# A change to a kernel

A Trainium2 kernel in raw Bass. Each change is traced through the code before it is run; then its result is given, and at the end why.

## The inputs

From the reference program:

~~~python
kernel_name = 'mk_gps_d1_gnn_r8_6ba634'
~~~

The reference program's inputs, by name, type and shape:

~~~text
x: float32 [6250, 256]
src: int32 [200000]
dst: int32 [200000]
L0_gnn_W_l: float32 [256, 256]
L0_gnn_b_l: float32 [256]
L0_gnn_W_r: float32 [256, 256]
L0_gnn_W_ln: float32 [256, 256]
L0_mix_w_qkv: float32 [256, 768]
L0_mix_b_qkv: float32 [768]
L0_mix_kln_g: float32 [32]
L0_mix_kln_b: float32 [32]
L0_mix_vln_g: float32 [32]
L0_mix_vln_b: float32 [32]
L0_mix_w1: float32 [256, 256]
L0_mix_b1: float32 [256]
L0_mix_w2: float32 [256, 256]
L0_mix_b2: float32 [256]
L0_ffn_Wr: float32 [256, 8]
L0_ffn_W1s: float32 [256, 1024]
L0_ffn_b1s: float32 [1024]
L0_ffn_W2s: float32 [1024, 256]
L0_ffn_b2s: float32 [256]
L0_ffn_W1p: float32 [8, 256, 1024]
L0_ffn_b1p: float32 [8, 1024]
L0_ffn_W2p: float32 [8, 1024, 256]
L0_ffn_b2p: float32 [8, 256]
~~~

## The kernel

This version passes the check below. Parts that the changes do not touch are left out, as marked.

~~~python
import concourse.bass as bass
from concourse import mybir
from contextlib import ExitStack
F32 = mybir.dt.float32
I16 = mybir.dt.int16
I32 = mybir.dt.int32
U32 = mybir.dt.uint32
ALU = mybir.AluOpType
ACT = mybir.ActivationFunctionType
AX = mybir.AxisListType.X
RMAX = bass.bass_isa.ReduceOp.max
IND = bass.IndirectOffsetOnAxis
ds = bass.ds
P = 128
NODES, D = 6250, 256
EDGES = 200000
NT = -(-NODES // P)
NP = NT * P
KD = D // P
U = 7
RING = 4
KT = 7
KI = -(-NT // KT)
NKV = NT
SLOT = ((0, 1), (2, 3), (4, 5), (6,))
# ... lines 26 to 31 stand in the diff
KF = F // P
E, TOPK = 8, 2
AHEAD = 2
PADROWS = NP + P
AREA = NP + P
SLOTS = E * AREA + P
BOTH = 2 * P
LAG = -(-(E * (BOTH - 1) + 1) // (TOPK * P))
PICK = LAG + 1
FIRST = PICK + 1
# ... lines 42 to 52 left out
Q = 4
WIN = P // Q
PARTS = [tuple(u for u in (2 * j, 2 * j + 1) if u < U) for j in range(Q)]
BEYOND = 64
def node_steps(eng, p_r, begin, step, plain, flush=None):
    touched = eng.alloc_register("touched")
    eng.reg_mov(p_r, 0)
    def both(edges):
        with eng.If_lt(p_r, 1):
            step(0, edges, second=False)
        with eng.Else():
            step(eng.snap(p_r, min_val=1, max_val=NT - 1), edges)
        eng.reg_add(p_r, p_r, 1)
    with eng.Fori(KI, NI) as it:
        edges = begin(it)
# ... lines 68 to 72 left out
    if flush is not None:
        flush()
    p = eng.snap(p_r, min_val=0, max_val=NT - 1)
# ... lines 76 to 78 left out
class Word:
    def __init__(self, eng, row, most, name="word"):
        self.eng, self.row, self.most = eng, row, most
        self.word = eng.alloc_register(name)
    def look_up(self, it):
        self.eng.reg_mov(self.word, self.eng.value_load(self.row[:, ds(NI - it, 1)], min_val=0, max_val=self.most))
    def now(self):
        return self.eng.snap(self.word, min_val=0, max_val=self.most)
class Own:
    def __init__(self, eng, sem, ready):
        self.eng, self.sem, self.ready = eng, sem, ready
        self.done = eng.alloc_register("own_done")
        eng.reg_mov(self.done, 0)
    def mark(self, ins):
        ins.then_inc(self.sem, 1)
        self.eng.reg_add(self.done, self.done, 1)
# ... lines 95 to 97 left out
    def step(self, ins, constant_wait=False):
        ins.then_inc(self.sem, 1)
        self.eng.reg_add(self.done, self.done, 1)
# ... lines 101 to 103 left out
def gps_layer(nc, x, idx, dst, wl, bl, wr, wln, wkv, bkv, wq, bq, kvg, kvb, w1, b1, w2, b2, wrt,
# ... lines 105 to 107 left out
    with ctx:
        def sb(name, shape, dt=F32):
            return ctx.enter_context(nc.sbuf_tensor(name, shape, dt))
# ... lines 111 to 146 left out
        region = sb("region", [P, NT * D + RING * U * RW])
        x_s = region[:, 0:NT * D].rearrange("p (t d) -> p t d", d=D)
        ring = [region[:, NT * D + b * U * RW:][:, 0:U * RW].rearrange("p (u d) -> p u d", d=RW) for b in range(RING)]
        at = 0
        w1p_s, w2p_s = [], []
        for h in range(2):
            w1p_s.append(region[:, at:at + KD * F].rearrange("p (k f) -> p k f", f=F))
            w2p_s.append(region[:, at + KD * F:at + 2 * KD * F].rearrange("p (j d) -> p j d", d=D))
            at += 2 * KD * F
        hid2_s = region[:, at:at + 2 * F].rearrange("p (j t) -> p j t", t=BOTH)
        at += 2 * F
        b2p_s = region[:, at:at + E * D].rearrange("p (e d) -> p e d", d=D)
        b1p_s = region[:, at + E * D:at + E * (D + KF)].rearrange("p (e j) -> p e j", j=KF)
        assert at + E * (D + KF) <= NT * D
        late = sb("late", [P, NT * RW])
        agg_s = late[:, :].rearrange("p (t d) -> p t d", d=RW)
        dst_s = sb("dst_s", [P, (NG + 2) * U], I16)
        row_s = sb("row_s", [P, (NG + 2) * U], mybir.dt.uint8)
# ... lines 165 to 171 stand in the diff
        part_s = sb("part_s", [P, RW])
        NS = NG + 2
        span_s = sb("span_s", [1, 2 * NS], I32)
        word_s = sb("word_s", [1, 3, NI + 1], I32)
        hot_flat = onehot[:, :, :].rearrange("p a b -> p (a b)")
        tile_i = hot_flat[:, 0:2 * NS].bitcast(I32)
        node_i = hot_flat[:, 2 * NS:3 * NS].bitcast(I32)
        xg_s, yg_s, gb2_s = ([late[:, (2 * i + h) * RW:][:, 0:RW] for h in range(2)] for i in range(3))
        yg_s, gb2_s = ([a[:, 0:D] for a in b] for b in (yg_s, gb2_s))
        tick_s = [late[0:1, 6 * RW + h * KF:][:, 0:KF] for h in range(4)]
        pad_s = late[:, 7 * RW:8 * RW]
        stok_s = [sb(f"stok_s{h}", [P, 1], I32) for h in range(2)]
# ... lines 184 to 188 left out
        stok2_s = sb("stok2_s", [P, 2], I32)
        next2_s = sb("next2_s", [P, 2], I32)
        gate2_s = sb("gate2_s", [P, 2])
        pick_s = sb("pick_s", [1, 2], I32)
        pad_i = sb("pad_i", [1, E], I32)
# ... lines 194 to 198 left out
        dst32_s = flat[:, 0:(NG + 2) * U].bitcast(I32)
        rel_s = flat[:, 0:(NG + 2) * U]
# ... lines 201 to 206 left out
        list_rows = down_flat[0:1, 2 * Q * NS:2 * Q * NS + 4 * NI]
# ... lines 208 to 237 left out
        posi_s = sb("posi_s", [P, TOPK], I32)
# ... lines 239 to 242 left out
        tabi_s = late[0:1, tab_at + 4 * LIST:tab_at + 7 * LIST].bitcast(I32).rearrange("p (a b) -> p a b", b=LIST)
        bkv_s = act_s[0:1, :, :].rearrange("p a b -> p (a b)")
        nti_s = sb("nti_s", [1, 2, E], I32)
# ... lines 246 to 252 left out
        p_y = pb("p_y", [P, 2, D])
        p_kv = [(p_a[:, :, :].rearrange("p a b -> p (a b)"), p_c[:, :, :].rearrange("p a b -> p (a b)"),
                 p_h[0][:, :, :].rearrange("p a b -> p (a b)"), p_h[1][:, :, :].rearrange("p a b -> p (a b)"))[i % 4]
                for i in range(NT)]
        p_win, p_place = p_agg0[:, 0:RW], p_agg1[:, 0:RW]
        p_mix, p_gnn = (p_a[:, i:i + 2, :].rearrange("p a b -> p (a b)") for i in (0, 2))
        HALF = KF // 2
        up_bank = (p_h[0], p_h[1], p_a)
        h_wide = [up_bank[j // 2 % 3][:, j % 2 * 2:j % 2 * 2 + 2, :].rearrange("p a b -> p (a b)") for j in range(KF)]
        h_one = [p_h[j // HALF][:, j % HALF, :] for j in range(KF)]
# ... lines 263 to 269 stand in the diff
            pick taken rows rin rb dt dtc dh dgl dy dyg dw1 dw2
            bp w1p0 w1p1 w2p0 w2p1 pads tok0 tok1 bias0 bias1 xg0 xg1 yt ytc yh ygl yy yg0 yg1 scat""".split()
        S = {n: sem(f"s_{n}") for n in names}
        s_row = [sem(f"s_row{b}") for b in range(RING)]
        block = ctx.enter_context(nc.Block())
        def rows(ap, t, n=P):
# ... lines 276 to 281 stand in the diff
                 (wkv_s[:, :, :], wkv), (bkv_s[:, :], bkv)]
        loads_late = [(triu_s[:, :], triu), (eoff_s[:, :], eoff), (wl_s[:, :, :], wl),
                      (wr_s[:, :, :], wr), (wln_s[:, :, :], wln), (bl_s[:, :], bl),
                      (wq_s[:, :, :], wq), (bq_s[:, :], bq), (kvg_s[:, :], kvg),
                      (kvb_s[:, :], kvb), (w1_s[:, :, :], w1), (b1_s[:, :], b1), (w2_s[:, :, :], w2),
                      (b2_s[:, :], b2), (wrt_s[:, :, :], wrt), (b1s_s[:, :], b1s),
                      (b2s_s[:, :], b2s), (hmask_s[:, :, :], hmask)]
        for i, of in enumerate((kvg, kvb)):
            for r in range(P // HC):
                loads_late.append((kcol_s[r * HC:(r + 1) * HC, i:i + 1], of[0:1, 0:HC].rearrange("o d -> d o")))
        WLATE = 16 * len(loads_late)
        WTS = 16 * len(loads)
        @block.sync
        def _(sp):
            for c in range(NT // XCH):
                sp.dma_start(x_s[:, c * XCH:(c + 1) * XCH, :],
                             x[c * XCH * P:(c + 1) * XCH * P, :].rearrange("(t p) d -> p t d", p=P)
# ... lines 299 to 312 stand in the diff
            sp.dma_start(out[NP:NP + P // 2, :], zero_s[0:P // 2, :]).then_inc(S["ost"], 16)
            sp.wait_ge(S["xnst"], 16 * (NT // XCH))
            for to, of in loads_late:
                sp.dma_start(to, of).then_inc(S["wlate"], 16)
            sp.wait_ge(S["span"], 2)
            sp.wait_ge(S["rel"], 1)
# ... lines 319 to 326 stand in the diff
            e_r, o_r, picks = (sp.alloc_register(n) for n in ("expert", "first_row", "picks"))
            for r in (e_r, o_r, picks):
                sp.reg_mov(r, 0)
            unpicked, unpaired = sp.alloc_register("unpicked"), sp.alloc_register("unpaired")
            sp.reg_mov(unpicked, PICK - 1)
            sp.reg_mov(unpaired, FIRST - 1)
            def look_up_pick():
                sp.reg_add(picks, picks, 1)
                sp.wait_ge(S["const"], 3)
                sp.wait_ge(S["pick"], picks)
                sp.reg_mov(e_r, sp.value_load(pick_s[0:1, 0:1], min_val=0, max_val=E - 1))
                sp.reg_mov(o_r, sp.value_load(pick_s[0:1, 1:2], min_val=0, max_val=SLOTS - BOTH))
                sp.sem_inc(S["taken"], 1)
            def load_pair(p):
                e = sp.snap(e_r, min_val=0, max_val=E - 1)
                o = sp.snap(o_r, min_val=0, max_val=SLOTS - BOTH)
                d = sp.snap(picks, min_val=1, max_val=PAIRS)
# ... lines 344 to 347 left out
                sp.dma_start(rows2_s[:, :, :], slot_d[ds(o, BOTH), :].rearrange("(h p) w -> p h w", p=P)
                             ).then_inc(S["rows"], 16)
                sp.wait_ge(S["dh"], d * KF)
                sp.dma_start(w1p_s[0], w1p[ds(e, 1), :, :].squeeze(0).rearrange("(k p) f -> p k f", p=P)
                             ).then_inc(S["dw1"], 16)
                sp.wait_ge(S["dy"], d)
                sp.dma_start(w2p_s[0], w2p[ds(e, 1), :, :].squeeze(0).rearrange("(j p) d -> p j d", p=P)
                             ).then_inc(S["dw2"], 16)
            def step(p, edges, first=True, second=True):
                t, done = at_tile(p), p * -1 + NT
                if first:
                    sp.wait_ge(S["x2"], p + 1)
                    sp.dma_start(xr_s[:, :], rows(x, t)).then_inc(S["xr"], 16)
                    sp.dma_start(xnr_s[:, :], rows(xn_d, t)).then_inc(S["xnr"], 16)
                if edges is not None:
                    plain(edges)
                if second and first:
                    if not isinstance(p, int):
                        with sp.If_lt(unpicked, p_r):
                            look_up_pick()
                            load_pair(p)
# ... lines 369 to 382 stand in the diff
            p_r = sp.alloc_register("tile")
            node_steps(sp, p_r, lambda it: (it, word.now() >> RING), step, plain)
            flag, turned = sp.alloc_register("flag"), sp.alloc_register("turned")
            def load_weights(h, s):
                e = sp.value_load(tabi_s[0:1, 0, ds(s, 1)], min_val=0, max_val=E - 1)
                return (lambda: sp.dma_start(w1p_s[1 - h], w1p[ds(e, 1), :, :].squeeze(0).rearrange("(k p) f -> p k f", p=P)
                                             ).then_inc(S[f"w1p{h}"], 16),
                        lambda: sp.dma_start(w2p_s[1 - h], w2p[ds(e, 1), :, :].squeeze(0).rearrange("(j p) d -> p j d", p=P)
                                             ).then_inc(S[f"w2p{h}"], 16))
            def load_rows(h, s):
                o = sp.value_load(tabi_s[0:1, 1, ds(s, 1)], min_val=0, max_val=SLOTS - P)
                sp.dma_start(xg_s[h], slot_d[ds(o, P), :]).then_inc(S[f"xg{h}"], 16)
            sp.wait_ge(S["padi"], 1)
            for e in range(E):
                o = sp.value_load(pad_i[0:1, e:e + 1], min_val=0, max_val=SLOTS - P)
                sp.dma_start(slot_d[ds(o, P), :], pad_s).then_inc(S["pads"], 16)
# ... lines 399 to 411 left out
            sp.dma_start(rows(out, 0), o_s[:, :]).then_inc(S["ost"], 16)
            with sp.Fori(0, STEPS // 2) as it:
                for h in range(2):
                    s = 2 * it + h
                    o = sp.value_load(tabi_s[0:1, 1, ds(s + AHEAD, 1)], min_val=0, max_val=SLOTS - P)
                    same = sp.value_load(tabi_s[0:1, 2, ds(s + AHEAD, 1)], min_val=0, max_val=1)
                    sp.reg_mov(turned, sp.snap(s + 1))
                    sp.wait_ge(S[f"tok{h}"], it + 1)
                    sp.wait_ge(S["yt"], turned)
                    sp.dma_start(xg_s[h], slot_d[ds(o, P), :]).then_inc(S[f"xg{h}"], 16)
# ... lines 422 to 438 left out
        def _(pool):
# ... lines 440 to 442 left out
            for b in range(RING):
                last = nc.gpsimd.memset(ring[b][:, :, D:RW], 1.0)
            last.then_inc(S["const"], 1)
            pool.wait_ge(S["const"], 3)
            for i in (2, 3):
                pool.dma_start(out[NP + i * P // 4:NP + (i + 1) * P // 4, :], zero_s[0:P // 4, :]
                               ).then_inc(S["scat"], 16)
                pool.dma_start(slot_d[SLOTS - P + i:SLOTS - P + i + 1, 0:D], zero_s[0:1, :]).then_inc(S["sc"], 16)
            pool.wait_ge(S["ext"], 1)
# ... lines 452 to 474 stand in the diff
                word.look_up(edges[0] + 1)
                plain(edges)
            def scatter_slots():
                pool.wait_ge(S["const"], 3)
                pool.wait_ge(S["pay"], turn)
                for k in range(TOPK):
                    pool.indirect_dma_start(out=slot_d, out_offset=IND(ap=posi_s[:, k:k + 1], axis=0),
                                            in_=xfp_s[:, k, :], in_offset=None).then_inc(S["sc"], 16)
            def add_pair(h):
# ... lines 484 to 487 left out
                pool.indirect_dma_start(out=out, out_offset=IND(ap=stok2_s[:, h:h + 1], axis=0),
                                        in_=yg2_s[:, h, :], in_offset=None, compute_op=ALU.add).then_inc(S["scat"], 16)
            def step(p, edges, first=True, second=True):
                if edges is not None:
                    word.look_up(edges[0] + 1)
                for b in range(RING):
                    if edges is not None:
                        gather_edges(b)
                    if b == 1 and second:
                        with pool.If_lt(unpaired, turn):
                            pool.reg_add(pairs, pairs, 1)
                            pool.reg_add(stored, stored, 16)
                            add_pair(0)
                    if b == 2 and second:
                        with pool.If_lt(one, turn):
                            scatter_slots()
# ... lines 504 to 511 stand in the diff
            one = pool.alloc_register("one")
            pool.reg_mov(one, 1)
            pool.wait_ge(S["span"], 2)
            word = Word(pool, word_s[0:1, 0, :], WIDE * NT - 1)
            word.look_up(KI)
            unpaired, pairs, pairs32, stored = (pool.alloc_register(n) for n in ("unpaired", "pairs", "pairs32", "stored"))
            pool.reg_mov(unpaired, FIRST)
            pool.reg_mov(pairs, 1)
            pool.reg_mov(pairs32, 32)
            pool.reg_mov(stored, 16 * (FIRST - 2))
            p_r = pool.alloc_register("tile")
            node_steps(pool, p_r, lambda it: (it, word.now() >> RING), step, next_edges)
            scatter_slots()
            pool.wait_ge(S["ost"], 16 * NT + 16)
            pool.reg_add(pairs, pairs, 1)
# ... lines 527 to 529 left out
            turn2 = pool.alloc_register("turn2")
            pool.reg_mov(turn2, 2)
            done16 = pool.alloc_register("done16")
            pool.reg_mov(done16, 32 * (PAIRS + 1))
            with pool.Fori(0, STEPS // 2) as it:
                for h in range(2):
# ... lines 536 to 538 left out
                    pool.indirect_dma_start(out=out, out_offset=IND(ap=stok_s[h][:, 0:1], axis=0),
                                            in_=yg_s[h][:, :], in_offset=None, compute_op=ALU.add
                                            ).then_inc(S["scat"], 16)
                    pool.reg_add(done16, done16, 16)
                pool.reg_add(turn2, turn2, 1)
            pool.wait_ge(S["scat"], 32 * (PAIRS + 1) + 16 * STEPS)
        @block.scalar
        def _(act):
# ... lines 547 to 588 left out
            act.wait_ge(S["wlate"], WLATE)
            act.wait_ge(S["bqk"], 1)
            nc.scalar.activation(c_s[:, 0:2], p_h[1][:, 0, 0:2], ACT.Copy).then_inc(S["bqc"], 1)
            for n in ("tc", "relu", "g1"):
                act.sem_inc(S[n], 1)
            act.sem_inc(S["gl"], KF)
            act.sem_inc(S["xfp"], 1)
            pairs, unpaired = act.alloc_register("pairs"), act.alloc_register("unpaired")
            act.reg_mov(pairs, 0)
            act.reg_mov(unpaired, FIRST - 1)
            unturned = act.alloc_register("unturned")
            act.reg_mov(unturned, FIRST - 2)
            def pair(at, between):
                act.reg_add(pairs, pairs, 1)
                k = act.snap(pairs, min_val=1, max_val=PAIRS)
                act.wait_ge(S["rb"], k)
                for j in range(KF):
                    if j == at:
# ... lines 607 to 611 left out
            def copy_pair():
                act.wait_ge(S["dt"], act.snap(pairs, min_val=0, max_val=PAIRS - 1) + 2)
                nc.scalar.activation(xgt_s[:, :, :].rearrange("p k t -> p (k t)"), p_t[:, :, :].rearrange("p a b -> p (a b)"),
                                     ACT.Copy).then_inc(S["dtc"], 1)
            def step(p, edges, first=True, second=True):
# ... lines 617 to 636 left out
                if second:
                    if not isinstance(p, int):
# ... lines 639 to 665 left out
                if edges is not None:
                    word.look_up(edges[0] + 1)
                if second and first:
                    exps()
                if first and not isinstance(p, int):
# ... lines 671 to 676 left out
            word = Word(act, word_s[0:1, 0, :], WIDE * NT - 1)
            word.look_up(KI)
            p_r = act.alloc_register("tile")
            node_steps(act, p_r, lambda it: (it, word.now() >> RING), step, lambda edges: word.look_up(edges[0] + 1))
# ... lines 681 to 696 left out
        def _(dve):
            V = nc.vector
            own = Own(dve, S["own_dve"], (S["const"], 3))
            for n in ("x2", "o", "pos", "pay", "rin", "taken", "dyg"):
                dve.sem_inc(S[n], 1)
            def layer_norm(c):
# ... lines 703 to 709 left out
                V.tensor_scalar(ve_s[:, 0:XCH], mv_s[:, :, 1:2].squeeze(2), EPS, None, ALU.add).then_inc(S["ve"], 1)
                dve.wait_ge(S["sd"], c + 1)
                own.step(V.reciprocal(rs_s[:, 0:XCH], sd_s[:, 0:XCH]))
                V.scalar_tensor_tensor(out=nb_s[:, :], in0=mv_s[:, :, 0:1].squeeze(2), scalar=-1.0, in1=rs_s[:, 0:XCH],
# ... lines 714 to 718 left out
            by_group = dst_s[:, :].rearrange("p (g u) -> p g u", u=U)
            paired, single = by_group[:, :, 0:U - 1].rearrange("p g (j r) -> p g j r", r=2), by_group[:, :, U - 1:U]
            def extents():
                dve.wait_ge(S["dstin"], 16)
                def pads_first(to):
                    V.tensor_copy(to[:, 0:2 * U], dst32_s[:, NG * U:])
                    return V.tensor_copy(to[:, 2 * U:], dst32_s[:, 0:NG * U])
                own.step(pads_first(dst_s))
                most, least = (ext_s[:, i * Q * NS:(i + 1) * Q * NS].rearrange("p (g j) -> p g j", j=Q) for i in range(2))
                for to, op in ((most, ALU.max), (least, ALU.min)):
                    V.tensor_reduce(to[:, :, 0:Q - 1], paired, AX, op)
                    last = V.tensor_copy(to[:, :, Q - 1:Q], single)
# ... lines 731 to 746 left out
            dve.sem_inc(S["added"], 1)
            dve.sem_inc(S["part"], 1)
# ... lines 749 to 753 left out
            touch, other, word, spare_s = (list_rows[:, i * NI:(i + 1) * NI] for i in range(4))
            def group_of(row, b):
                return row[0:1, RING + 1 - b:][:, 0:RING * (NI - 1) + 1:RING]
# ... lines 757 to 760 left out
            while n < NI:
                V.tensor_tensor(other[:, n:NI], touch[:, n:NI], touch[:, 0:NI - n], ALU.max)
# ... lines 763 to 766 left out
            def pack(row, total, spare, terms):
                terms = [(group_of(source, b + shift), float(first * base ** b))
                         for source, shift, first, base in terms for b in range(RING)]
                for i, (part, factor) in enumerate(terms):
                    to = word_s[:, row, 1:] if i == len(terms) - 1 else spare
                    own.step(V.scalar_tensor_tensor(out=to, in0=part, scalar=factor, in1=total,
                                                    op0=ALU.mult, op1=ALU.add))
                    total, spare = spare, total
            own.step(V.tensor_copy(word, other))
            pack(0, word, spare_s, [(wide_f, 0, 1, 2)])
            own.step(V.tensor_scalar(word, other, float(WIDE), None, ALU.mult))
            pack(1, word, spare_s, [(wide_f, 1, 1, 2), (flag_s[0:1, :], 1, WIDE, 2)])
            own.step(V.memset(word, 0.0))
            pack(2, word, spare_s, [(span_s, 1, 1, 64)])
# ... lines 781 to 786 left out
            from_base = rel_s.rearrange("p (g u) -> p g u", u=U)
            V.tensor_tensor(from_base[:, :, 0:U - 1].rearrange("p g (j r) -> p g j r", r=2), paired,
                            span4_s[:, :, 0:Q - 1].unsqueeze(3).to_broadcast([P, NS, Q - 1, 2]), ALU.add)
            own.step(V.tensor_tensor(from_base[:, :, U - 1:U], single, span4_s[:, :, Q - 1:Q], ALU.add))
# ... lines 791 to 794 left out
            for j in range(Q):
                q = slice(j * WIN, (j + 1) * WIN)
                last = V.tensor_scalar(node_i[q, 0:NS], neg[q, :, j:j + 1].squeeze(2), -1.0, rcol_s[q, :],
# ... lines 798 to 801 left out
            dve.sem_inc(S["rel"], 1)
            xq = dve.alloc_register("extra_dve")
# ... lines 804 to 806 left out
            def hot(g, t):
                return V.scalar_tensor_tensor(out=onehot[:, :, :],
                                              in0=dst_s[:, ds(g * U, U)].unsqueeze(2).to_broadcast([P, U, P]),
                                              scalar=tcol_s[:, ds(t, 1)],
                                              in1=iota_s[:, :].unsqueeze(1).to_broadcast([P, U, P]),
                                              op0=ALU.subtract, op1=ALU.is_equal)
            def window(g, b):
                V.tensor_tensor(winhot[:, b % 2, :, :], row_s[:, ds(g * U, U)].unsqueeze(2).to_broadcast([P, U, WIN]),
                                iota_s[:, 0:WIN].unsqueeze(1).to_broadcast([P, U, WIN]), ALU.is_equal)
                V.tensor_scalar(placehot[:, b % 2, :], iota_s[:, :], node_s[:, ds(g, 1)], None, ALU.is_equal
                                ).then_inc(S["oneh"], 1)
            def add(t):
                a = agg_s[:, ds(t, 1), :]
                return V.tensor_tensor(a, a, p_place.unsqueeze(1), ALU.add)
            wide = dve.alloc_register("wide_dve")
            several = [dve.alloc_register(f"several{i}") for i in range(2)]
            last_r, tail_r, wide0 = (dve.alloc_register(n) for n in ("last_tile", "tail_tile", "wide_first"))
            word = Word(dve, word_s[0:1, 1, :], SEVERAL * NT - 1)
            tiles = Word(dve, word_s[0:1, 2, :], 64 ** RING - 1, "last_tiles")
            def look_up(it):
                word.look_up(it)
                tiles.look_up(it)
            def begin(it):
                bits = word.now()
                return it, bits >> (2 * RING), bits, tiles.now(), [dve.snap(last_r, min_val=0, max_val=NT - 1)]
            def extra(g, hi):
                lo = dve.value_load(span_s[0:1, ds(g + NS, 1)], min_val=0, max_val=NT - 1)
                with dve.Fori(lo, dve.snap(hi + 1)) as t:
                    t = dve.snap(t, min_val=0, max_val=NT - 1)
                    hot(g, t).then_inc(S["xoneh"], 1)
                    dve.wait_ge(S["const"], 3)
                    dve.wait_ge(S["xpass"], xq)
                    own.step(add(t))
                    dve.reg_add(xq, xq, 1)
            def state(edges, b):
                it, _, bits, tiles, last = edges
                dve.reg_mov(several[b % 2], (bits >> (RING + b - 1)) & 1)
                last.append(dve.snap((tiles >> (6 * (b - 1))) & 63).with_bounds(min_val=0, max_val=NT - 1))
# ... lines 845 to 851 left out
                g = at_group(edges[0], b)
                dve.reg_mov(wide, (edges[2] >> (b - 1)) & 1)
                with dve.If_eq(wide, 1):
                    extra(g, edges[4][b])
            def rest_later(edges):
                dve.reg_mov(wide0, (edges[2] >> (RING - 1)) & 1)
            def enter_edges(edges):
                finish(edges, -1)
                state(edges, 1)
                narrow(edges, 1)
# ... lines 862 to 871 stand in the diff
                g = RING * it + b
                mixed = at_group(it, b)
                def ready():
                    dve.wait_ge(S["const"], 3)
                    dve.wait_ge(S["placed"], g + 1)
                    dve.wait_ge(S["added"], g + 1)
                with dve.If_eq(several[b % 2], 0):
                    ready()
                    add(tile).then_inc(S["added"], 1)
                with dve.Else():
                    ready()
                    a = agg_s[:, ds(tile, 1), :].squeeze(1)
                    V.scalar_tensor_tensor(out=a, in0=p_place, scalar=upper_s[:, ds(mixed, 1)], in1=a,
                                           op0=ALU.mult, op1=ALU.add)
                    own.step(V.tensor_scalar(lower_s[:, 0:1], upper_s[:, ds(mixed, 1)], -1.0, 1.0, ALU.mult, ALU.add))
                    t = dve.snap(tile - 1).with_bounds(min_val=0, max_val=NT - 1)
                    a = agg_s[:, ds(t, 1), :].squeeze(1)
                    V.scalar_tensor_tensor(out=a, in0=p_place, scalar=lower_s[:, 0:1], in1=a,
                                           op0=ALU.mult, op1=ALU.add).then_inc(S["added"], 1)
# ... lines 891 to 915 left out
            hi = dve.value_load(span_s[0:1, start:start + 1], min_val=0, max_val=NT - 1)
            dve.reg_mov(last_r, hi)
            extra(start, hi)
            dve.reg_mov(several[0], 0)
            window(start, 0)
            window(at_group(0, 1), 1)
            look_up(0)
            def kv_iteration(it):
                edges = begin(it)
# ... lines 925 to 930 stand in the diff
                            scale(m - 1)
                        squares(m)
                        if j == SLOT[b][0] and (it, b) != (KI - 1, RING - 1):
                            finish(edges, b)
                            if b == RING - 2:
                                look_up(it + 1)
                            if b < RING - 1:
                                state(edges, b + 2)
                            narrow(edges, b + 2)
# ... lines 940 to 945 stand in the diff
            scale(NT - 1)
            own.step(V.tensor_scalar(base_s[:, :], iota_s[:, 0:E], float(AREA), None, ALU.mult))
            pend, best, onef, cur, rows_f, was = (pickf_s[:, i, :] for i in range(6))
            own.step(V.tensor_copy(cur, base_s[0:1, :]), True)
            pairs, picks, e_next, e_now = (dve.alloc_register(n) for n in ("pairs", "picks", "expert_next", "expert_now"))
            unpicked, unpaired = dve.alloc_register("unpicked"), dve.alloc_register("unpaired")
            for r, v in ((pairs, 0), (picks, 0), (e_next, 0), (e_now, 0), (unpicked, PICK - 1), (unpaired, FIRST - 1)):
                dve.reg_mov(r, v)
            def pair_in():
                dve.reg_add(pairs, pairs, 1)
                dve.reg_mov(e_now, e_next)
                k = dve.snap(pairs, min_val=1, max_val=PAIRS)
                dve.wait_ge(S["const"], 3)
                dve.wait_ge(S["rows"], 16 * k)
                V.tensor_copy(next2_s[:, :], rows2_s[:, :, D:D + 1].squeeze(2).bitcast(I32))
                own.step(V.tensor_copy(gate2_s[:, :], rows2_s[:, :, D + 1:RW].squeeze(2)))
                dve.sem_inc(S["rin"], 1)
            def next_bias():
                e = dve.snap(e_next, min_val=0, max_val=E - 1)
                dve.wait_ge(S["const"], 3)
                dve.wait_ge(S["bp"], 32)
                V.tensor_copy(b1_h[0][:, :], b1p_s[:, ds(e, 1), :].squeeze(1)).then_inc(S["rb"], 1)
            def pick(p):
                dve.reg_add(picks, picks, 1)
                k = dve.snap(picks, min_val=1, max_val=PAIRS)
# ... lines 971 to 982 left out
                dve.sem_inc(S["pick"], 1)
                dve.reg_mov(e_next, dve.value_load(pick_s[0:1, 0:1], min_val=0, max_val=E - 1))
            def pair_out():
                k = dve.snap(pairs, min_val=1, max_val=PAIRS)
                e = dve.snap(e_now, min_val=0, max_val=E - 1)
# ... lines 988 to 990 left out
                V.tensor_copy(stok2_s[:, :], next2_s[:, :])
                for h in range(2):
                    i = V.tensor_tensor(yg2_s[:, h, :], p_y[:, h, :], b2p_s[:, ds(e, 1), :].squeeze(1), ALU.add)
                own.step(i)
                for h in range(2):
                    i = V.tensor_scalar(yg2_s[:, h, :], yg2_s[:, h, :], gate2_s[:, h:h + 1], None, ALU.mult)
                i.then_inc(S["dyg"], 1)
            gk, bk = kcol_s[:, 0:1], kcol_s[:, 1:2]
            blocks = [hmask_s[:, c, c * P:(c + 1) * P] for c in range(KD)]
# ... lines 1000 to 1005 stand in the diff
            own.step(last)
            dve.sem_inc(S["kvc"], 1)
            own.step(V.tensor_reduce(kcol_s[:, 2:4], sums_s[:, 0:KD, :], AX, ALU.add))
            own.step(V.tensor_scalar(kcol_s[:, 2:4], kcol_s[:, 2:4], 1.0 / HC, -float(NODES), ALU.mult, ALU.add))
            own.step(V.tensor_scalar(kcol_s[:, 4:5], bk, float(NODES), None, ALU.mult))
            for c in range(KD):
                last = V.scalar_tensor_tensor(out=kcol_s[:, 2 + c:3 + c], in0=kcol_s[:, 2 + c:3 + c], scalar=gk,
                                              in1=kcol_s[:, 4:5], op0=ALU.mult, op1=ALU.add)
            own.step(V.tensor_tensor(kcol_s[:, 5:6], bk, gk, ALU.subtract))
# ... lines 1015 to 1030 left out
            at = p_t[:, :, :].rearrange("p (c a) b -> p c (a b)", c=KD)
            dve.wait_ge(S["at"], 1)
            for c, a in enumerate((mean_s, t1_s)):
                o = 1 - c
                last = V.tensor_copy(a[:, o * P:(o + 1) * P], at[:, c, o * P:(o + 1) * P])
                last = V.tensor_tensor(a[:, c * P:(c + 1) * P], at[:, c, c * P:(c + 1) * P], id_s[:, :], ALU.add)
# ... lines 1037 to 1040 left out
            def mean(p, edges):
                t = at_tile(p)
                dve.wait_ge(S["added"], NG + 1 if edges is None else RING * edges[0] + 1)
                own.step(V.tensor_scalar(c_s[:, 0:1], agg_s[:, ds(t, 1), D:D + 1].squeeze(1), 1.0, None, ALU.max))
                own.step(V.reciprocal(c_s[:, 1:2], c_s[:, 0:1]))
                V.tensor_scalar(mean_s[:, :], agg_s[:, ds(t, 1), 0:D].squeeze(1), c_s[:, 1:2], None, ALU.mult
# ... lines 1047 to 1065 left out
            def payload(p):
# ... lines 1067 to 1071 left out
                V.tensor_scalar(xfp_s[:, :, D:D + 1].squeeze(2).bitcast(I32), tcol_s[:, NT:NT + 1].to_broadcast([P, TOPK]),
                                tcol_s[:, ds(p * -1 + NT, 1)], None, ALU.add)
# ... lines 1074 to 1103 left out
            def padding():
                own.step(V.memset(pad_s, 0.0))
                own.step(V.tensor_scalar(pad_s[:, D:D + 1].bitcast(I32), tcol_s[:, NT:NT + 1], float(NP), None, ALU.add))
                V.tensor_copy(pad_i[:, :], base_s[0:1, :]).then_inc(S["padi"], 1)
            def tables():
# ... lines 1109 to 1126 left out
                expert, before, row = (tabf_s[:, i, :] for i in range(3))
# ... lines 1128 to 1130 left out
                own.step(V.scalar_tensor_tensor(out=row, in0=before, scalar=float(P), in1=row, op0=ALU.mult, op1=ALU.add))
                own.step(V.tensor_scalar(row, row, cur[:, 0:1], -float(SLOTS - P), ALU.add, ALU.add))
                own.step(V.tensor_scalar(before, step_no, last[:, E - 1:E], None, ALU.is_lt))
                own.step(V.tensor_tensor(row, row, before, ALU.mult))
                V.tensor_scalar(tabi_s[:, 1, :], row, float(SLOTS - P), None, ALU.add).then_inc(S["tab"], 1)
            def only(least, part):
                with dve.If_lt(least, p_r):
                    part()
            def closing_step():
# ... lines 1140 to 1147 left out
                dve.sem_inc(S["yg0"], 1)
                shared_out(NT, y_bank[1])
                dve.wait_ge(S["o"], NT + 1)
                dve.sem_inc(S["yg1"], 1)
            def late_step():
                p = dve.snap(p_r, min_val=0, max_val=NT - 1)
                mean(p, None)
                def routed():
                    p = dve.snap(p_r, min_val=1, max_val=NT - 1)
# ... lines 1157 to 1163 left out
                only(none, lambda: shared_out(dve.snap(p_r, min_val=1, max_val=NT - 1)))
                normalise(p)
                def paid():
                    p = dve.snap(p_r, min_val=1, max_val=NT - 1)
# ... lines 1168 to 1170 left out
                dve.reg_add(p_r, p_r, 1)
            def iteration(edges):
                def node(part):
                    with dve.If_lt(p_r, touched):
                        part(dve.snap(p_r, min_val=0, max_val=NT - 1))
                def follows(part):
                    def checked():
                        with dve.If_lt(p_r, touched):
                            part(dve.snap(p_r, min_val=1, max_val=NT - 1))
# ... lines 1180 to 1187 left out
                def finish_node(p):
                    gnn_mix(p)
                    only(none, lambda: shared_out(dve.snap(p_r, min_val=1, max_val=NT - 1)))
                    normalise(p)
                def pay(p):
                    only(unpicked, next_bias)
                    payload(p)
                dve.reg_mov(touched, edges[1])
                enter_edges(edges)
                node(enter)
                follows(choose)
                finish(edges, 0)
                state(edges, 2)
# ... lines 1201 to 1218 stand in the diff
                with dve.If_lt(p_r, touched):
                    dve.reg_add(p_r, p_r, 1)
            dve.sem_inc(S["ex"], 1)
            p_r, touched, none = (dve.alloc_register(n) for n in ("tile", "touched", "none"))
            dve.reg_mov(p_r, 0)
            dve.reg_mov(none, 0)
            with dve.Fori(KI, NI) as it:
                iteration(begin(it))
            finish((NI, None, None, None, ()), -1)
            with dve.Fori(dve.snap(p_r, min_val=0, max_val=NT - 1), NT):
                late_step()
            closing_step()
            def rows_in(h, s, n):
# ... lines 1232 to 1234 left out
                e = dve.value_load(tabi_s[0:1, 0, ds(s, 1)], min_val=0, max_val=E - 1)
                own.step(V.tensor_copy(gate_s[h][:, :], xg_s[h][:, D + 1:RW]), True)
                own.step(V.tensor_scalar(gb2_s[h], b2p_s[:, ds(e, 1), :].squeeze(1), gate_s[h][:, :], None, ALU.mult),
                         True)
                V.tensor_copy(b1_h[h][:, :], b1p_s[:, ds(e, 1), :].squeeze(1)).then_inc(S[f"bias{h}"], 1)
# ... lines 1240 to 1242 left out
            with dve.Fori(0, STEPS // 2) as it:
                for h in range(2):
# ... lines 1245 to 1248 left out
                    V.tensor_copy(stok_s[h][:, :], xg_s[h][:, D:D + 1].bitcast(I32)).then_inc(S[f"tok{h}"], 1)
# ... lines 1250 to 1254 left out
        def _(pe):
            mm = nc.tensor.matmul
            pe.sem_inc(S["pass_"], RING)
# ... lines 1258 to 1260 left out
            xq = pe.alloc_register("extra_pe")
            pe.reg_mov(xq, 1)
            wide = pe.alloc_register("wide_pe")
            def sums(b):
                for u in range(U):
                    m = mm(p_place, onehot[:, u, :], ring[b][:, u, :], start=u == 0, stop=u == U - 1)
# ... lines 1267 to 1274 left out
            word = Word(pe, word_s[0:1, 0, :], WIDE * NT - 1)
            def begin(it):
                bits = word.now()
                return it, bits >> RING, bits
            def aggregate(edges, b):
# ... lines 1280 to 1282 left out
                pe.wait_ge(s_row[b], 16 * U * (it + 1))
                with pe.If_eq(wide, 1):
                    hi = pe.value_load(span_s[0:1, ds(at_group(it, b), 1)], min_val=0, max_val=NT - 1)
                    lo = pe.value_load(span_s[0:1, ds(at_group(it, b) + NS, 1)], min_val=0, max_val=NT - 1)
                    with pe.Fori(lo, pe.snap(hi + 1)):
                        pe.wait_ge(S["const"], 3)
                        pe.wait_ge(S["added"], g + 1)
                        pe.wait_ge(S["xoneh"], xq)
                        sums(b).then_inc(S["xpass"], 1)
                        pe.reg_add(xq, xq, 1)
                pe.wait_ge(S["oneh"], g + 1)
                pe.wait_ge(S["part"], g + 1)
                window_sums(b).then_inc(S["pass_"], 1)
                if b == 0:
                    word.look_up(it + 1)
            def place(edges, b):
                g = RING * edges[0] + b
                pe.wait_ge(S["part"], g + 2)
                pe.wait_ge(S["added"], g + 1)
                mm(p_place, placehot[:, b % 2, :], part_s[:, :], start=True, stop=True).then_inc(S["placed"], 1)
            def transpose(to, of):
                return nc.tensor.transpose(to, of, id_s[:, :])
# ... lines 1305 to 1344 left out
            word.look_up(0)
# ... lines 1346 to 1361 left out
            m.then_inc(S["at"], 1)
# ... lines 1363 to 1366 left out
            at = (mean_s, t1_s)
            for c in range(KD):
                for k in range(KD):
                    mm(p_h[0][:, 2 * c:2 * c + 2, :].rearrange("p a b -> p (a b)"), at[k][:, c * P:(c + 1) * P], w1_s[:, k, :],
# ... lines 1371 to 1377 left out
            for n in ("mix2", "y", "dt", "dy"):
                pe.sem_inc(S[n], 1)
            pe.sem_inc(S["h"], KF)
            pe.sem_inc(S["dh"], KF)
            pairs, unpaired = pe.alloc_register("pairs"), pe.alloc_register("unpaired")
            pe.reg_mov(pairs, 0)
            pe.reg_mov(unpaired, FIRST - 1)
            unturned = pe.alloc_register("unturned")
            pe.reg_mov(unturned, FIRST - 2)
            pe.wait_ge(S["c1"], 1)
            pe.wait_ge(S["wup"], 32)
# ... lines 1389 to 1445 left out
            def pair_no():
                return pe.snap(pairs, min_val=0, max_val=PAIRS - 1)
            def pair_rows(p):
                pe.wait_ge(S["rows"], 16 * pair_no() + 16)
# ... lines 1450 to 1478 left out
            def step(p, edges, first=True, second=True):
                def sum_group(b):
                    if edges is not None:
# ... lines 1482 to 1499 left out
                def second_half():
# ... lines 1501 to 1504 left out
                    pe.reg_add(pairs, pairs, 1)
                sum_group(0)
                if second:
                    if not isinstance(p, int):
# ... lines 1509 to 1519 left out
                if second:
                    if not isinstance(p, int):
# ... lines 1522 to 1535 left out
                if not first:
                    pe.wait_ge(S["added"], NG + 1)
# ... lines 1538 to 1540 left out
                if second:
                    pe.wait_ge(S["o"], p)
                    pe.wait_ge(S["dyg"], pe.snap(pairs, min_val=0, max_val=PAIRS) + 1)
# ... lines 1544 to 1561 left out
                if first and not isinstance(p, int):
# ... lines 1563 to 1568 left out
            p_r = pe.alloc_register("tile")
            node_steps(pe, p_r, begin, step, plain, lambda: place((NI,), -1))
# ... lines 1571 to 1608 left out
def kernel(**inputs):
# ... lines 1610 to 1623 left out
    src = np.zeros((NG + RING) * U * P, np.int32)
    src[:EDGES] = v["src"]
    dst = np.full((NG + 2) * U * P, NP - 1, np.int32)
# ... lines 1627 to 1629 left out
    a = {
        "x": x,
        "idx": src.reshape(NG + RING, U, P).transpose(0, 2, 1),
        "dst": dst.reshape((NG + 2) * U, P).T,
# ... lines 1634 to 1659 left out
    for name in ["x", "idx", "dst"] + _WEIGHTS + _CONSTS:
# ... lines 1661 to 1667 left out
~~~

## The check

Each version is built for the chip and then run in the instruction-level simulator with its race detector on. The run must end, and the outputs must be finite and agree with the reference within bounds. A version can fail by a data race, a semaphore race, a deadlock, NaN or inf, wrong values, a read of memory that it has not written, or a refusal by the build. The simulator fills memory that was never written with NaN and refuses most reads of bytes that still belong to an earlier tile. The race detector takes semaphore waits and drains, with what follows from them, as order. Queue order serves between TensorE's matmuls and transposes, except in the row-tile case below; on another engine it does not order a compute instruction's write after an earlier compute instruction's read, whatever the distance. It also counts as data races, when nothing orders them, two engines on one PSUM bank and 32-partition quadrant, reads included; two matmuls from different row tiles of one tiling mode into one bank and quadrant; and two Pool instructions in which different Q7 cores both read or both write the same 16 partitions, the cores being counted from each operand's start partition. A wait on an engine's compute instruction covers its earlier compute instructions. Most reads of SBUF or PSUM bytes last written under another tensor's name are refused, padding included.

## Change 1, to the kernel above

~~~diff
--- before.py
+++ after.py
@@ -26,6 +26,7 @@
 assert KI * KT == NT
 NI = -(-EDGES // (P * U * RING))
 NG = NI * RING
+SHELF = 8
 HEADS, HC = 8, 32
 NH2 = 2 * HEADS
 F = 1024
@@ -165,7 +166,8 @@
         node_s = sb("node_s", [P, NG + 2])
         upper_s = sb("upper_s", [P, NG + 2])
         lower_s = sb("lower_s", [P, 2])
-        idx_s = [sb(f"idx_s{b}", [P, U], I32) for b in range(RING)]
+        idx_s = sb("idx_s", [P, RING, U], I32)
+        lists_s = sb("lists_s", [P, SHELF * RING, U], I32)
         onehot = sb("onehot", [P, U, P])
         winhot = sb("winhot", [P, 2, U, WIN])
         placehot = sb("placehot", [P, 2, P])
@@ -263,7 +265,7 @@
         y_bank = (p_y[:, 0, :], p_agg1[:, 0:D])
         WIDE, SEVERAL = 2 ** RING, 4 ** RING
         names = """wts wlate const dstin xin0 xin1 xin2 xin3 xin4 xin5 xin6 xn nrm xna xnst aggz ext extr span own_dve
-            idx0 idx1 idx2 idx3 oneh pass_ part placed added xoneh xpass rel wup
+            idxin lists idx oneh pass_ part placed added xoneh xpass rel wup
             wk wkc kvt kvtc proj kvn sq ssq ve sd kvp kvs kvc kvcs kvm at atc bqk bqc m1 c1
             xr xnr mean tm tc sage mix1 relu g1 mix2 x2 ve2 sd2 xf xfp txf xfc lg h gl y o ost
             mx ex sel cnt pos pay sc padi tab
@@ -276,6 +278,14 @@
             return ap[ds(t * n, n), :]
         def at_group(it, b):
             return it * -RING + (RING * NI + 1 - b)
+        def shelf_of(it):
+            return (it * -1 + (NI - 1 + SHELF)) & (SHELF - 1)
+        SPANS = [[1, 1]]
+        for it in range(2, SHELF):
+            if shelf_of(it) + 1 == shelf_of(it - 1):
+                SPANS[-1][1] = it
+            else:
+                SPANS.append([it, it])
         def at_tile(p):
             return p * -1 + (NT - 1)
         loads = [(id_s[:, :], ident), (valid_s[:, :], valid), (iota_s[:, :], iota), (tcol_s[:, :], tcol),
@@ -299,14 +309,27 @@
                              ).then_inc(S[f"xin{c}"], 16)
                 if c == EXT_AT:
                     sp.dma_start(dst32_s, dst).then_inc(S["dstin"], 16)
-            def load_idx(b, rev):
-                sp.dma_start(idx_s[b][:, :], idx[ds(RING * rev + (RING - 1 - b), 1), :, :].squeeze(0)
-                             ).then_inc(S[f"idx{b}"], 16)
-            def next_idx(b, it, rev):
-                sp.wait_ge(s_row[b], 16 * U * (it + 1))
-                load_idx(b, rev)
-            for b in range(RING):
-                load_idx(b, NI - 1)
+            def first_lists():
+                for b in range(RING):
+                    sp.dma_start(idx_s[:, b, :], idx[RING * NI - 1 - b:RING * NI - b, :, :].squeeze(0)
+                                 ).then_inc(S["idxin"], 16)
+                for near, far in SPANS:
+                    rows, to = NI - 1 - far, shelf_of(far)
+                    n = RING * (far - near + 1)
+                    sp.dma_start(lists_s[:, RING * to:RING * to + n, :], idx[RING * rows:RING * rows + n, :, :].rearrange("g p u -> p g u")
+                                 ).then_inc(S["lists"], 16)
+            row_r, shelf_r = sp.alloc_register("list_rows"), sp.alloc_register("shelf")
+            def next_lists(it):
+                rev = it * -1 + (NI - 1)
+                sp.reg_mov(shelf_r, sp.snap((rev & (SHELF - 1)) * RING))
+                ahead = it * -1 + (NI - 1 - SHELF)
+                sp.reg_mov(row_r, sp.snap((ahead - ((ahead + 63) >> 6) * ahead) * RING))
+                sp.wait_ge(S["idx"], it * RING + (RING + 1))
+                sp.wait_ge(S["lists"], it * 16 + 16 * len(SPANS))
+                sp.dma_start(lists_s[:, ds(sp.snap(shelf_r, min_val=0, max_val=(SHELF - 1) * RING), RING), :],
+                             idx[ds(sp.snap(row_r, min_val=0, max_val=RING * (NI - 1)), RING), :, :].rearrange("g p u -> p g u")
+                             ).then_inc(S["lists"], 16)
+            first_lists()
             for to, of in loads:
                 sp.dma_start(to, of).then_inc(S["wts"], 16)
             sp.wait_ge(S["const"], 3)
@@ -319,8 +342,7 @@
             sp.dma_start(w1s_s[:, :, :], w1s).then_inc(S["wup"], 16)
             sp.dma_start(w2s_s[:, :, :], w2s).then_inc(S["wup"], 16)
             with sp.Fori(0, KI) as it:
-                for b in range(RING):
-                    next_idx(b, it, it * -1 + (NI - 2))
+                next_lists(it)
             sp.wait_ge(S["kvt"], NT)
             sp.dma_start(b1p_s, b1p.rearrange("e p j -> p e j")).then_inc(S["bp"], 16)
             sp.dma_start(b2p_s, b2p.unsqueeze(0).to_broadcast([P, E, D])).then_inc(S["bp"], 16)
@@ -369,14 +391,9 @@
                 if second and first:
                     sp.wait_ge(S["o"], p + 1)
                     sp.dma_start(rows(out, done), o_s[:, :]).then_inc(S["ost"], 16)
-            rev_r = sp.alloc_register("next_rows")
             def plain(edges):
-                rev = edges[0] * -1 + (NI - 1)
-                sp.reg_mov(rev_r, sp.snap(rev - ((rev + 63) >> 6)))
-                for b in range(RING):
-                    next_idx(b, edges[0], sp.snap(rev_r, min_val=0, max_val=NI - 1))
-                    if b == 0:
-                        word.look_up(edges[0] + 1)
+                next_lists(edges[0])
+                word.look_up(edges[0] + 1)
             sp.wait_ge(S["c1"], 1)
             word = Word(sp, word_s[0:1, 0, :], WIDE * NT - 1)
             word.look_up(KI)
@@ -452,23 +469,22 @@
             nc.gpsimd.partition_all_reduce(extr_s[:, :], ext_s[:, :], P, RMAX).then_inc(S["extr"], 1)
             pool.wait_ge(S["xnst"], 16 * (NT // XCH))
             turn = pool.alloc_register("turn")
-            turn16 = pool.alloc_register("turn16")
             group = pool.alloc_register("group")
             pool.reg_mov(group, 2)
-            pool.reg_mov(turn16, 16)
+            pool.sem_inc(S["idx"], RING + 1)
+            pool.wait_ge(S["idxin"], 16 * RING)
             def gather_edges(b):
                 pool.wait_ge(S["const"], 3)
-                pool.wait_ge(S[f"idx{b}"], turn16)
+                pool.wait_ge(S["idx"], group)
                 pool.wait_ge(S["pass_"], group)
                 for u in range(U):
                     pool.indirect_dma_start(
                         out=ring[b][:, u, 0:D], out_offset=None, in_=xn_d,
-                        in_offset=IND(ap=idx_s[b][:, u:u + 1], axis=0)).then_inc(s_row[b], 16)
+                        in_offset=IND(ap=idx_s[:, b, u:u + 1], axis=0)).then_inc(s_row[b], 16)
                 pool.reg_add(group, group, 1)
             def plain(edges):
                 for b in range(RING):
                     gather_edges(b)
-                pool.reg_add(turn16, turn16, 16)
             with pool.Fori(0, KI) as it:
                 plain((it,))
             def next_edges(edges):
@@ -504,8 +520,6 @@
                         with pool.If_lt(unpaired, turn):
                             add_pair(1)
                             pool.reg_add(pairs32, pairs32, 32)
-                if edges is not None:
-                    pool.reg_add(turn16, turn16, 16)
                 pool.reg_add(turn, turn, 1)
             pool.wait_ge(S["sc"], 32)
             pool.reg_mov(turn, 0)
@@ -862,10 +876,18 @@
                 with dve.If_eq(wide0, 1):
                     extra(at_group(edges[0], 0), edges[4][0])
                 keep_part(edges, 0)
+                dve.wait_ge(S["lists"], edges[0] * 16 + 16 * (len(SPANS) + 2 - SHELF))
+                next_rows(edges[0] + 1, 0)
             def keep_part(edges, b):
                 dve.wait_ge(S["const"], 3)
                 dve.wait_ge(S["pass_"], RING * edges[0] + b + RING + 1)
                 V.tensor_copy(part_s[:, :], p_win).then_inc(S["part"], 1)
+            def next_rows(it, b):
+                if isinstance(it, int):
+                    at = shelf_of(it) * RING
+                else:
+                    at = dve.snap(shelf_of(it) * RING).with_bounds(min_val=0, max_val=(SHELF - 1) * RING)
+                V.tensor_copy(idx_s[:, b, :], lists_s[:, ds(at + (RING - 1 - b), 1), :].squeeze(1)).then_inc(S["idx"], 1)
             def finish(edges, b):
                 it, _, bits, tiles, last = edges
                 tile = last[b] if b >= 0 else dve.snap(tail_r, min_val=0, max_val=NT - 1)
@@ -925,6 +947,7 @@
                 state(edges, 1)
                 for b in range(RING):
                     keep_part(edges, b)
+                    next_rows(it + 1, b)
                     for j in SLOT[b]:
                         m = KT * it + j
                         if m:
@@ -940,6 +963,7 @@
                     if (it, b) != (KI - 1, RING - 1):
                         prepare_rest(edges, b + 1)
                 rest_later(edges)
+            dve.wait_ge(S["lists"], 16 * len(SPANS))
             null_weights()
             for it in range(KI):
                 kv_iteration(it)
@@ -1000,6 +1024,7 @@
             gv, bv = (v[:, HC:].unsqueeze(1).to_broadcast([P, P // HC, HC]) for v in (kvg_s, kvb_s))
             def by_head(a):
                 return a.rearrange("p (h e) -> p h e", e=HC)
+            dve.wait_ge(S["wlate"], WLATE)
             dve.wait_ge(S["kvs"], NT + 1)
             for c in range(KD):
                 last = V.tensor_tensor(sums_s[:, c, :], p_y[:, c, 0:P], blocks[c], ALU.mult)
@@ -1201,18 +1226,21 @@
                 narrow(edges, 2)
                 prepare_rest(edges, 1)
                 keep_part(edges, 1)
+                next_rows(edges[0] + 1, 1)
                 follows(place)
                 finish(edges, 1)
                 state(edges, 3)
                 narrow(edges, 3)
                 prepare_rest(edges, 2)
                 keep_part(edges, 2)
+                next_rows(edges[0] + 1, 2)
                 finish(edges, 2)
                 look_up(edges[0] + 1)
                 state(edges, 4)
                 narrow(edges, 4)
                 prepare_rest(edges, 3)
                 keep_part(edges, 3)
+                next_rows(edges[0] + 1, 3)
                 rest_later(edges)
                 node(finish_node)
                 follows(pay)
~~~

### Trace

1. The diff, in order.
- `SHELF = 8`.
- `idx_s` becomes one tensor `[P, RING, U]`; new `lists_s` is `[P, 32, 7]` I32.
- Semaphores `idx0..3` become `idxin`, `lists`, `idx`.
- `shelf_of` and `SPANS` are added.
- SP: `first_lists`, and `next_lists` with registers `row_r`, `shelf_r`.
- The SP KI loop and SP `plain` call `next_lists`.
- Pool: `turn16` goes; `sem_inc(S["idx"], RING + 1)`, a wait on `idxin`, and the gather waits `idx >= group`.
- DVE: `next_rows` copies from `lists_s` to `idx_s`, with waits on `lists`, and a `wlate` wait before `sums_s`.

2. Constants. P·U·RING = 3584, so NI = ceil(200000/3584) = 56 and NG = 224. NT = 49 and KI = 7. `src.reshape(NG + RING, U, P).transpose(0, 2, 1)` gives `idx` 228 rows of `[128, 7]`. `lists_s` takes 32·7·4 = 896 bytes per partition, and the four old `idx_s` tensors become one of the same size. The growth is small.

3. First lists. `shelf_of(it)` = (63 − it) & 7: it=1 gives 6, it=7 gives 0, it=8 gives 7. Each step down from 6 to 0 satisfies `shelf_of(it) + 1 == shelf_of(it - 1)`, so SPANS = [[1, 7]]. The DMA has rows = 48, to = 0, n = 28: `lists_s[:, 0:28]` receives `idx[192:220]`. For it=1 and b=0, `next_rows` reads entry 24 + 3 = 27, which is idx row 219. The old code loaded 4·54 + 3 = 219. For it=0, `idx[223 - b]` goes straight into `idx_s`, as before. These agree. The destination keeps partitions in dim 0 after `"g p u -> p g u"`.

4. Can Pool read `idx_s` early? Pool adds 5 to `idx` and waits `idxin >= 64`, which is four DMAs of 16. The Trainium skill's DMA page says a full increment means the data has landed, and 64 is all four. `group` starts at 2, so gathers 0 to 3 need 2 to 5 and pass; gather 4 needs 6, the first DVE copy for it=1, b=0. Each later gather needs one further copy. The RAW closes.

5. Can the DVE copy overwrite a list still in use? `keep_part` waits `pass_ >= RING * it + b + RING + 1` first. PE's window pass for that group follows `pe.wait_ge(s_row[b], 16 * U * (it + 1))`, so all seven gathers of that list are complete. The WAR closes. The same chain places Pool's first `sem_inc` before any DVE increment, so the two kinds of increment cannot substitute for each other.

6. Shelf reuse. `next_lists(it)` waits `idx >= 4·it + 5`. At it=0 that is 5, and shelf 7 held nothing. At it=1 it is 9: the four copies of list 1, whose shelf 6 is overwritten. It also waits `lists >= 16·it + 16`, so only one DMA is in flight and a count cannot be filled by a later one. In the DVE KI loop, lists 1 to 7 are all in the first span, covered by `lists >= 16`. In `enter_edges` at it=7 the threshold is 112 + 16·(1 + 2 − 8) = 32: the first span and `next_lists(0)`, which should hold list 8. At it=55 it is 800, reached by `next_lists(48)`. No cycle appears: SP in the KI loop waits only for DVE copies up to it=5 (4·6 + 5 = 29), which need only already loaded lists.

7. Which rows does `next_lists` fetch? The lines are `ahead = it * -1 + (NI - 1 - SHELF)` and `sp.reg_mov(row_r, sp.snap((ahead - ((ahead + 63) >> 6) * ahead) * RING))`. At it=0, ahead = 47, and list 8 needs rows starting at 4·47 = 188. The code computes (47 + 63) >> 6 = 110 >> 6 = 1, then 47 − 1·47 = 0. So `row_r` = 0 and `idx[0:4]` goes to shelf 7. At it=6, ahead = 41: 104 >> 6 = 1, row 0 again. At it=30, ahead = 17: 80 >> 6 = 1, row 0. At it=46, ahead = 1: 64 >> 6 = 1, row 0. Multiplication binds before subtraction, so the factor removes the whole positive value. The shift is 1 exactly where ahead is positive, so the expression has its clamp inverted.

8. The negative side. At it=47, ahead = 0 and row 0 is right. At it=48, ahead = −1: 62 >> 6 = 0, so −1 − 0 = −1 and `row_r` = −4. At it=55, ahead = −8: 55 >> 6 = 0, and `row_r` = −32. Are these trips run? SP's `plain(edges)` calls `next_lists(edges[0])` for every edge iteration, and node_steps runs `eng.Fori(KI, NI)`, it = 7 to 55. So they run unless an earlier stop occurs. The address is `ds(sp.snap(row_r, min_val=0, max_val=RING * (NI - 1)), RING)`: the declared range is 0 to 220, and the value −4 lies outside it and before the first byte of `idx`. Declaring the minimum does not alter the value. The old code clamped: `rev - ((rev + 63) >> 6)` yields rev − 1 for positive rev and 0 at rev = 0.

9. Do the earlier wrong lists stop the run? Row 0 to 3 hold valid source nodes, so gathers from list 8 onward read existing `xn_d` rows: finite but wrong sums, seen only when outputs are compared. The out-of-range access at it=48 comes before that comparison.

10. Remaining places. `next_rows(56)` at it=55 reads shelf 7, within 32 entries, and nothing gathers it. The added `wlate` wait reaches WLATE, whose loads do not depend on that point. `next_rows` with a register keeps `at` between 0 and 28, so at + 3 ≤ 31.

11. Weighing. Synchronisation closes throughout. The row formula is wrong on every schedule: lists 8 to 54 come from rows 0 to 3, which alone would give wrong values, and from it=48 the DMA start row is −4, outside `idx` and its declared bounds. The out-of-bounds access is forecast to be met first, during the run; should the simulator let it through, wrong values follow.

Verdict before the run: it reads memory that it has not written, or goes out of bounds (chance of passing: 4 in 100).

### Result

The version read memory that it had not written, or went out of bounds.

~~~text
OOBError: RegAP byte_offset=4294952960 out of bounds for memref in_idx with byte size max_offset=817152
~~~

## Trying a fix

Steps 7 and 8 found it. `max_offset=817152` is 228 rows of 3584 bytes in `in_idx`; 4294952960 is 2^32 − 14336, hence −4 rows, the `row_r` of `it` = 48. Positive `ahead` must be kept and negative `ahead` cleared, in the `row_r` line itself.

~~~diff
--- before.py
+++ after.py
@@ -324,5 +324,5 @@
                 sp.reg_mov(shelf_r, sp.snap((rev & (SHELF - 1)) * RING))
                 ahead = it * -1 + (NI - 1 - SHELF)
-                sp.reg_mov(row_r, sp.snap((ahead - ((ahead + 63) >> 6) * ahead) * RING))
+                sp.reg_mov(row_r, sp.snap(((ahead + 63) >> 6) * ahead * RING))
                 sp.wait_ge(S["idx"], it * RING + (RING + 1))
                 sp.wait_ge(S["lists"], it * 16 + 16 * len(SPANS))
~~~

The factor is 1 for `ahead` from 1 to 47 and 0 from −8 to 0, so the start row runs 188, 184 down to 4, then stays 0. List 8 + `it` now gets rows `4 * (47 - it)`, which `next_rows` expects on that shelf. Counts and space are unchanged, and the product form already passed the build. The remaining risk is a race or a wrong value that the early stop hid; the waits on `lists` and `idx` recount correctly. Chance of passing: 87 in 100.

The patched version passed the check.

The run confirms that the patched `row_r` line removes the bad address and that the outputs agree with the reference; the patched version was not run on a chip. The patch cures the fault: the row stops at 0 and lists 8 to 54 come from their own rows. It adds no wait and gives up nothing of the change. No other printed place shows the same slip.

## Why change 1 failed

The rule that decides the case is that an access must lie inside its tensor, and it comes from the message. The bounds given to `snap` only declare a range. Before the change, `rev - ((rev + 63) >> 6)` took 1 from a positive `rev` and left 0 at 0. A chip would be harmed too: by the code, lists 8 to 54 come from rows 0 to 3. The effect of the bad address there is not run.

The trace in hindsight. The forecast was right. Steps 7 and 8 decided it, and both hold.

The result bears out step 8's statement that declaring the minimum does not alter the value, and is in line with step 9: the earlier wrong lists did not stop the run. The second fault named, rows 0 to 3 for lists 8 to 54, is absent from the patched version, where list 8 starts at row 188. That those wrong rows alone would fail the comparison is not run. Step 8 rests partly on `node_steps`, some lines of which are left out.

To carry over. When the clamp on a computed address is written or rewritten, evaluate it at a positive value, at zero and on the last trip, and do not count `snap` bounds as a clamp.
